# Ordering of the subset-maximum joins on the vector engine, within the pipelined sparse neighbour-max phase

A Trainium2 kernel in raw Bass, reviewed for correctness before it was run.

## The reference

~~~python
import numpy as np
import jax
import jax.numpy as jnp
def _softmax(x, axis=-1):
    return jax.nn.softmax(x, axis=axis)
def _gelu(x):
    return jax.nn.gelu(x, approximate=True)
def _silu(x):
    return jax.nn.silu(x)
def _sigmoid(x):
    return jax.nn.sigmoid(x)
def _layernorm(x, axis=-1, eps=1e-05):
    m = jnp.mean(x, axis=axis, keepdims=True)
    v = jnp.var(x, axis=axis, keepdims=True)
    return (x - m) / jnp.sqrt(v + eps)
def _scatter_add(tgt, idx, src, axis=0):
    return tgt.at[idx].add(src)
def _segment_sum(src, seg, n):
    return jax.ops.segment_sum(src, seg, n)
kernel_name = 'mk_adj_preln_d2_adj_r2_c76716'
def setup_inputs(seed: int=0):
    np.random.seed(seed)
    _w = jnp.asarray
    def _rec_inputs():
        import jax
        import jax.numpy as jnp
        _gk = jax.random.key(seed)
        x = -0.000929 + 1 * jax.random.normal(jax.random.fold_in(_gk, 1), (4096, 128), jnp.float32)
        _a = jax.random.bernoulli(jax.random.fold_in(_gk, 2), 0.00195312, (4096, 4096))
        _a = jnp.logical_or(_a, jnp.swapaxes(_a, -1, -2))
        _a = jnp.logical_or(_a, jnp.eye(4096, dtype=bool))
        adj = _a.astype(jnp.int32)
        return (x, adj)
    x, adj = _rec_inputs()
    def _L0_gnn_setup():
        import jax, jax.numpy as jnp
        import numpy as np
        from jax import lax
        N = 4096
        D = 128
        CHUNK = 128
        key = jax.random.key(seed)
        k1, k2 = jax.random.split(key)
        x = jax.random.normal(k1, (N, D), dtype=jnp.float32)
        adj = jax.random.randint(k2, (N, N), 0, 2, dtype=jnp.int32)
        return {'x': x, 'adj': adj}
    _L0_gnn_all = _L0_gnn_setup()
    _L0_gnn_in = {k: v for k, v in _L0_gnn_all.items() if k in ()}
    del _L0_gnn_all
    def _L1_gnn_setup():
        import jax, jax.numpy as jnp
        import numpy as np
        N = 4096
        D_IN = 128
        D_OUT = 128
        ALPHA = 0.2
        NEG = -9000000000000000.0
        key = jax.random.key(seed)
        k1, k2, k3, k4 = jax.random.split(key, 4)
        input = jax.random.normal(k1, (N, D_IN), dtype=jnp.float32)
        adj = jax.random.randint(k2, (N, N), 0, 2, dtype=jnp.int32)
        lim_w = 1.414 * np.sqrt(6.0 / (D_IN + D_OUT))
        W = jax.random.uniform(k3, (D_IN, D_OUT), jnp.float32, -lim_w, lim_w)
        lim_a = 1.414 * np.sqrt(6.0 / (2 * D_OUT + 1))
        a = jax.random.uniform(k4, (2 * D_OUT, 1), jnp.float32, -lim_a, lim_a)
        return {'input': input, 'adj': adj, 'W': W, 'a': a}
    _L1_gnn_all = _L1_gnn_setup()
    _L1_gnn_in = {k: v for k, v in _L1_gnn_all.items() if k in ('W', 'a')}
    del _L1_gnn_all
    return {'x': x, 'adj': adj, 'L1_gnn_W': _L1_gnn_in['W'], 'L1_gnn_a': _L1_gnn_in['a']}
def reference(x, adj, L1_gnn_W, L1_gnn_a):
    import jax
    import jax.numpy as jnp
    def _L0_gnn_ref(x, adj):
        import jax, jax.numpy as jnp
        import numpy as np
        from jax import lax
        N = 4096
        D = 128
        CHUNK = 128
        n, d = x.shape
        neg = jnp.finfo(x.dtype).min
        adj_chunks = adj.reshape(n // CHUNK, CHUNK, n)
        def step(carry, a):
            mask = a != 0
            masked = jnp.where(mask[:, :, None], x[None, :, :], neg)
            m = jnp.max(masked, axis=1)
            has_nbr = jnp.any(mask, axis=1)
            out = jnp.where(has_nbr[:, None], m, jnp.zeros((), x.dtype))
            return (carry, out)
        _, out = lax.scan(step, None, adj_chunks)
        return out.reshape(n, d)
    def _L1_gnn_ref(input, adj, W, a):
        import jax, jax.numpy as jnp
        import numpy as np
        N = 4096
        D_IN = 128
        D_OUT = 128
        ALPHA = 0.2
        NEG = -9000000000000000.0
        h = input @ W
        a1 = a[:D_OUT, 0]
        a2 = a[D_OUT:, 0]
        e = (h @ a1)[:, None] + (h @ a2)[None, :]
        e = jnp.where(e > 0, e, ALPHA * e)
        e = jnp.where(adj > 0, e, NEG)
        attention = jax.nn.softmax(e, axis=1)
        h_prime = attention @ h
        return jax.nn.elu(h_prime)
    h = jnp.maximum(_layernorm(x, axis=-1), 0.0)
    x = x + _L0_gnn_ref(h, adj)
    h = jnp.maximum(_layernorm(x, axis=-1), 0.0)
    x = x + _L1_gnn_ref(h, adj, L1_gnn_W, L1_gnn_a)
    return x
_drawn_inputs = setup_inputs
def setup_inputs(seed=0):
    import zlib
    import numpy as np
    out = dict(_drawn_inputs(seed))
    spreads = {}
    factors = {}
    for name, (base, spread) in spreads.items():
        noise = np.random.default_rng([zlib.crc32(name.encode()), seed]).standard_normal(out[name].shape)
        drawn = base * np.exp(spread * noise) if base else spread * noise
        out[name] = jnp.asarray(drawn.astype(out[name].dtype))
    for name, factor in factors.items():
        out[name] = (out[name] * factor).astype(out[name].dtype)
    return out
~~~

## The kernel before

This version failed with a data race:

~~~text
RaceCondition: Single-core race (core 0)
WRITE(keys) without proper synchronization with prior op READ(keys) which is DVE instruction #130, but this WRITE is only synchronized with DVE instructions through #129.
Prior Instruction I-6900 : DVE TensorTensor wait:S[subset_joined]>=3 out=[dt.float32@keys_set+7168:[[8192, 128], [1, 1024]]] in=[dt.float32@keys_set+4096:[[8192, 128], [1, 1024]], dt.float32@hs_set+384:[[4096, 128], [512, 8], [1, 128]]] op=AluOpType.max  update:S[subset_joined]++1
Current Instruction I-6910 : DVE TensorTensor wait:S[saved0]>=16 out=[dt.float32@keys_set+4096:[[8192, 128], [1, 1024]]] in=[dt.float32@hs_set:[[4096, 128], [512, 8], [1, 128]], dt.float32@hs_set+256:[[4096, 128], [512, 8], [1, 128]]] op=AluOpType.max  update:S[subset_joined]++1
~~~

Parts that the change does not touch are left out, as marked.

~~~python
import concourse.bass as bass
from concourse import mybir
from contextlib import ExitStack
F32, F16, BF16, I32 = mybir.dt.float32, mybir.dt.float16, mybir.dt.bfloat16, mybir.dt.int32
ALU, ACT, AX = mybir.AluOpType, mybir.ActivationFunctionType, mybir.AxisListType
P = 128
N = 4096
D = 128
C = N // P
TI = 512
TILES = N // TI
ROWS = TI // P
PAIR = 2
STEPS = C // PAIR
UNIT = 4
UNITS = STEPS // UNIT
UCOLS = UNIT * PAIR * P
W = PAIR * TI
MARK = 1024.0
HSCALE = 4096.0
QUAD = 4
SUBSETS = 1 << QUAD
GROUPS = C // QUAD
WORDS = GROUPS * P
SLOTS = 16
EPS = 1e-5
FAR = 2.0 ** 93
ALPHA = 0.2
def gnn_two_layers(nc, x, adj, w, a, out):
    ctx = ExitStack()
    with ctx:
        def sb(name, shape, dt, at=None):
            return (at or ctx).enter_context(nc.sbuf_tensor(name, shape, dt))
# ... lines 34 to 42 left out
        absent_rows = nc.dram_tensor("absent_rows", (N, N), BF16).ap()
        subset_max = nc.dram_tensor("subset_max", (SUBSETS * WORDS, D), F32).ap()
# ... lines 45 to 63 left out
def prepare(nc, x_rows, hs, h_hi, h_lo, ident_b, ident32, order_w, diff_i, diff, bit_w, word_i, word):
    ctx = ExitStack()
    with ctx:
        xs = ctx.enter_context(nc.sbuf_tensor("xs", [P, C, D], F32))
        stats = ctx.enter_context(nc.sbuf_tensor("ln1_stats", [P, C, 6], F32))
        mom = ctx.enter_context(nc.sbuf_tensor("ln1_mom", [P, C, 2], F32))
        std = ctx.enter_context(nc.sbuf_tensor("ln1_std", [P, C], F32))
        rstd = ctx.enter_context(nc.sbuf_tensor("ln1_rstd", [P, C], F32))
        eps = ctx.enter_context(nc.sbuf_tensor("ln1_eps", [P, 1], F32))
        sem = lambda name: ctx.enter_context(nc.semaphore(name))
# ... lines 74 to 76 left out
        G = C // 4
# ... lines 78 to 133 left out
def neighbour_max(nc, adj, absent_rows, subset_max, hs, h_hi, h_lo, ident_b, ident32, order_w, bit_w, word, best, left):
    ctx = ExitStack()
    with ctx:
        sb = lambda name, shape, dt: ctx.enter_context(nc.sbuf_tensor(name, shape, dt))
        ps = lambda name, shape, dt: ctx.enter_context(nc.psum_tensor(name, shape, dt))
        sem = lambda name: ctx.enter_context(nc.semaphore(name))
        ALL = TILES * STEPS
        LOADS = TILES * UNITS
        NG = 3
        LAG = 8
        RESTS = 6
# ... lines 145 to 152 left out
        entry = sb("entry", [P, C, SLOTS], I32)
        found = sb("found", [P, NG, SLOTS, D], F32)
        neg = sb("neg", [P, 1], F32)
        far = sb("far", [P, 1], F32)
        ones = sb("ones0", [P, P], F32)
        over = sb("over", [P, 2], F32)
        flag = sb("flag", [1, 1], I32)
        flip_ps = ps("flip_ps", [P, W], BF16)
        order_ps = ps("order_ps", [P, W], F32)
        pick_ps = [ps(f"pick_ps{i}", [P, W], F32) for i in range(2)]
        key_ps = ps("key_ps", [P, ROWS * P], F32)
        landed = [sem(f"landed{i}") for i in range(2)]
        kept = [sem(f"kept{i}") for i in range(2)]
        consts_made = sem("consts_made")
        mask_ready, flipped, edge_ready, ordered = sem("mask_ready"), sem("flipped"), sem("edge_ready"), sem("ordered")
        first_ready, rest_ready, picked, raised = sem("first_ready"), sem("rest_ready"), sem("picked"), sem("raised")
        digested, keyed, folded = sem("digested"), sem("keyed"), sem("folded")
        topped, entry_ready, reduced = sem("topped"), sem("entry_ready"), sem("reduced")
        gathered = [sem(f"gathered{i}") for i in range(NG)]
        joined, cleared = sem("subset_joined"), sem("subset_cleared")
        saved = [sem(f"saved{i}") for i in range(4)]
        saved_one = sem("saved_one")
        over_ready, summed, flag_ready = sem("over_ready"), sem("summed"), sem("flag_ready")
        again_in, again_flip, again_edge, again_sel, again_pick, again_max = (
            sem("again_" + e) for e in ("in", "flip", "edge", "sel", "pick", "max"))
        passed_pe, passed_dve, passed_sp = (sem("passed_" + e) for e in ("pe", "dve", "sp"))
        CHAINS = ((3, 1, 2), (7, 3, 4), (15, 7, 8), (11, 3, 8), (5, 1, 4), (13, 5, 8), (6, 2, 4), (14, 6, 8), (9, 1, 8), (10, 2, 8), (12, 4, 8))
        SINGLES = {1: 0, 2: 1, 4: 2, 8: 3}
        subset_rows = subset_max.rearrange("(m p g) d -> m p g d", p=P, g=GROUPS)
        one_of = lambda b: hs.rearrange("p (g b) d -> p b g d", b=QUAD)[:, b, :, :]
        spare = lambda i: keys[:, 1, i, :].rearrange("p (g d) -> p g d", d=D)
        slot_of = {m: i % 4 for i, (m, _, _) in enumerate(CHAINS)}
        many_of = lambda m: one_of(SINGLES[m]) if m in SINGLES else spare(slot_of[m])
        with nc.Block() as block:
            @block.sync
            def _(sp):
                def load(n):
                    q, u = n // UNITS, n % UNITS
                    sp.dma_start(stage[:, n % 2, :, :],
                                 adj[q * TI:(q + 1) * TI, u * UCOLS:(u + 1) * UCOLS].rearrange("(r p) j -> p r j", p=P)).then_inc(landed[n % 2], 16)
                def keep(n):
                    q, u = n // UNITS, n % UNITS
                    sp.dma_start(absent_rows[q * TI:(q + 1) * TI, u * UCOLS:(u + 1) * UCOLS].rearrange("(r p) j -> p r j", p=P),
                                 absent[:, n % 2, :, :]).then_inc(kept[n % 2], 16)
                load(0)
                load(1)
                for n in range(LOADS):
                    sp.wait_ge(mask_ready, (n + 1) * UNIT)
                    if n + 2 < LOADS:
                        load(n + 2)
                    keep(n)
                for i in range(2):
                    sp.wait_ge(kept[i], 16 * (LOADS // 2))
                sp.wait_ge(flag_ready, 1)
                redo = sp.value_load(flag[0:1, 0:1], min_val=0, max_val=1)
                with sp.If(redo > 0):
                    with sp.Fori(0, TILES) as q:
                        with sp.Fori(0, C) as c:
                            wait_apart(sp, again_flip, q * C + c + 1, passed_sp)
                            sp.dma_start(absent[:, 0, :, 0:P], absent_rows[bass.ds(q * TI, TI), bass.ds(c * P, P)].rearrange("(r p) j -> p r j", p=P)
                                         ).then_inc(again_in, 16)
                sp.end_ifs()
            @block.gpsimd
            def _(pool):
                for m, b in SINGLES.items():
                    nc.gpsimd.dma_start(subset_rows[m], one_of(b)).then_inc(saved_one, 16)
                for i, (m, part, bit) in enumerate(CHAINS):
                    pool.wait_ge(joined, i + 1)
                    nc.gpsimd.dma_start(subset_rows[m], spare(i % 4)).then_inc(saved[i % 4], 16)
                pool.wait_ge(saved[3], 32)
                nc.gpsimd.memset(spare(3), 0.0).then_inc(cleared, 1)
                pool.wait_ge(cleared, 1)
                nc.gpsimd.dma_start(subset_rows[0], spare(3)).then_inc(saved[3], 16)
                pool.wait_ge(saved_one, 64)
                for i in range(4):
                    pool.wait_ge(saved[i], 48)
                for n in range(C):
                    pool.wait_ge(entry_ready, n + 1)
                    if n >= NG:
                        pool.wait_ge(reduced, n - NG + 1)
                    for s in range(SLOTS):
                        nc.gpsimd.indirect_dma_start(found[:, n % NG, s, :], None, subset_max,
                                                     bass.IndirectOffsetOnAxis(entry[:, n, s:s + 1], 0)).then_inc(gathered[n % NG], 16)
            @block.scalar
            def _(act):
                def convert(g):
                    n, s = g // UNIT, g % UNIT
                    if s == 0:
                        act.wait_ge(landed[n % 2], 16 * (n // 2 + 1))
                        if n >= 2:
                            act.wait_ge(kept[n % 2], 16 * (n // 2))
                    nc.scalar.activation(absent[:, n % 2, :, s * PAIR * P:(s + 1) * PAIR * P],
                                         stage[:, n % 2, :, s * PAIR * P:(s + 1) * PAIR * P],
                                         ACT.Relu, scale=-FAR, bias=far[:, :]).then_inc(mask_ready, 1)
                def edges(g):
                    act.wait_ge(flipped, g + 1)
                    if g >= 2:
                        act.wait_ge(rest_ready, g - 1)
                    nc.scalar.activation(edge_t[:, g % 2, :], flip_ps[:, :], ACT.Relu, scale=-1.0, bias=1.0).then_inc(edge_ready, 1)
                def pick_first(g):
                    act.wait_ge(ordered, g + 1)
                    if g >= 2:
                        act.wait_ge(picked, g - 1)
                        act.wait_ge(rest_ready, g - 1)
                    nc.scalar.activation(first[:, g % 2, :], order_ps[:, :], ACT.Relu, scale=-1.0, bias=neg[:, :]).then_inc(first_ready, 1)
                act.wait_ge(consts_made, 1)
                for g in range(UNIT):
                    convert(g)
                edges(0)
                pick_first(0)
                edges(1)
                for g in range(ALL):
                    if g + 1 < ALL:
                        pick_first(g + 1)
                    if g + 2 < ALL:
                        edges(g + 2)
                    if g + UNIT < ALL:
                        convert(g + UNIT)
            @block.tensor
            def _(pe):
                def flip(g):
                    n, s = g // UNIT, g % UNIT
                    pe.wait_ge(mask_ready, g + 1)
                    if g >= 1:
                        pe.wait_ge(edge_ready, g)
                    for c in range(PAIR):
                        for r in range(ROWS):
                            last = nc.tensor.transpose(flip_ps[:, c * TI + r * P:c * TI + (r + 1) * P],
                                                       absent[:, n % 2, r, (s * PAIR + c) * P:(s * PAIR + c + 1) * P], ident_b[:, :])
                    last.then_inc(flipped, 1)
                def rank(g):
                    pe.wait_ge(edge_ready, g + 1)
                    if g >= 1:
                        pe.wait_ge(first_ready, g)
                    for c in range(PAIR):
                        last = nc.tensor.matmul(order_ps[:, c * TI:(c + 1) * TI], order_w[:, :], edge_t[:, g % 2, c * TI:(c + 1) * TI],
                                                start=True, stop=True)
                    last.then_inc(ordered, 1)
                def pick(g):
                    p = g % STEPS
                    pe.wait_ge(first_ready, g + 1)
                    if g >= 2:
                        pe.wait_ge(raised, g - 1)
                    for c in range(PAIR):
                        for part, h in enumerate((h_hi, h_lo)):
                            last = nc.tensor.matmul(pick_ps[g % 2][:, c * TI:(c + 1) * TI], h[:, p * PAIR + c, :],
                                                    first[:, g % 2, c * TI:(c + 1) * TI], start=part == 0, stop=part == 1)
                    last.then_inc(picked, 1)
                def digest(n, half):
                    if half == 0:
                        pe.wait_ge(rest_ready, 2 * n + 2)
                        if n >= 1:
                            pe.wait_ge(keyed, n)
                    for r in range(half * ROWS // 2, (half + 1) * ROWS // 2):
                        for b in range(QUAD):
                            g, c = 2 * n + b // PAIR, b % PAIR
                            last = nc.tensor.matmul(key_ps[:, r * P:(r + 1) * P], rest[:, g % RESTS, c * TI + r * P:c * TI + (r + 1) * P],
                                                    bit_w[:, b, :], start=b == 0, stop=b == QUAD - 1)
                    last.then_inc(digested, 1)
                flip(0)
                rank(0)
                flip(1)
                for g in range(ALL):
                    if g + 1 < ALL:
                        rank(g + 1)
                    if g + 2 < ALL:
                        flip(g + 2)
                    pick(g)
                    if g >= 2:
                        digest(g // 2 - 1, g % 2)
                for half in range(2):
                    digest(ALL // 2 - 1, half)
                pe.wait_ge(over_ready, 1)
                pe.wait_ge(keyed, ALL // 2)
                nc.tensor.matmul(key_ps[:, 0:1], ones[:, :], over[:, 1:2], start=True, stop=True).then_inc(summed, 1)
                pe.wait_ge(flag_ready, 1)
                redo = pe.value_load(flag[0:1, 0:1], min_val=0, max_val=1)
                pe.sem_inc(again_flip, 1)
                with pe.If(redo > 0):
                    with pe.Fori(0, TILES) as q:
                        with pe.Fori(0, C) as c:
                            wait_apart(pe, again_in, (q * C + c + 1) * 16, passed_pe)
                            for r in range(ROWS):
                                last = nc.tensor.transpose(flip_ps[:, r * P:(r + 1) * P], absent[:, 0, r, 0:P], ident_b[:, :])
                            last.then_inc(again_flip, 1)
                            with pe.Fori(0, P // 2) as e:
                                wait_apart(pe, again_sel, (q * C + c) * (P // 2) + e + 1, passed_pe)
                                for k in range(2):
                                    for part, h in enumerate((h_hi, h_lo)):
                                        last = nc.tensor.matmul(pick_ps[0][:, k * TI:(k + 1) * TI], h[:, bass.ds(c, 1), :].rearrange("p c d -> p (c d)"),
                                                                first[:, 0, k * TI:(k + 1) * TI], start=part == 0, stop=part == 1)
                                last.then_inc(again_pick, 1)
                pe.end_ifs()
            @block.vector
            def _(dve):
                V = nc.vector
                def join(i):
                    m, part, bit = CHAINS[i]
                    if i >= 4:
                        dve.wait_ge(saved[i % 4], 16 * (i // 4))
                    if part not in SINGLES:
                        dve.wait_ge(joined, i)
                    V.tensor_tensor(spare(i % 4), many_of(part), one_of(SINGLES[bit]), ALU.max).then_inc(joined, 1)
                def remain(g):
                    dve.wait_ge(first_ready, g + 1)
                    dve.wait_ge(edge_ready, g + 1)
                    if g >= RESTS:
                        dve.wait_ge(digested, 2 * ((g - RESTS) // 2 + 1))
                    V.tensor_tensor(rest[:, g % RESTS, :], edge_t[:, g % 2, :], first[:, g % 2, :], ALU.subtract).then_inc(rest_ready, 1)
                def take(g):
                    q, p = g // STEPS, g % STEPS
                    dve.wait_ge(picked, g + 1)
                    if p == 0:
                        V.tensor_scalar(acc[:, q % 2, :], pick_ps[g % 2][:, :], 0.0, None, ALU.max).then_inc(raised, 1)
                    else:
                        dve.wait_ge(raised, g)
                        V.tensor_tensor(acc[:, q % 2, :], pick_ps[g % 2][:, :], acc[:, q % 2, :], ALU.max).then_inc(raised, 1)
                def key(n):
                    q, g = n // GROUPS, n % GROUPS
                    if n == GROUPS:
                        for i in range(4):
                            dve.wait_ge(saved[i], 48)
                    dve.wait_ge(digested, 2 * n + 2)
                    V.scalar_tensor_tensor(out=keys[:, q % 2, :, g * P:(g + 1) * P], in0=key_ps[:, :].rearrange("p (r w) -> p r w", w=P), scalar=float(g),
                                           in1=word[:, :, :], op0=ALU.add, op1=ALU.add).then_inc(keyed, 1)
                def fold(q):
                    dve.wait_ge(raised, (q + 1) * STEPS)
                    V.tensor_tensor(best[:, q * TI:(q + 1) * TI], acc[:, q % 2, 0:TI], acc[:, q % 2, TI:W], ALU.max).then_inc(folded, 1)
                def search(n, i):
                    row = keys[:, n // ROWS % 2, n % ROWS, :]
                    if i == 0:
                        dve.wait_ge(keyed, (n // ROWS + 1) * GROUPS)
                        V.max(tops[:, n, 0:8], row).then_inc(topped, 1)
                    elif i == 1:
                        dve.wait_ge(topped, 3 * n + 1)
                        V.match_replace(out=row, in_to_replace=tops[:, n, 0:8], in_values=row, imm_value=-1.0).then_inc(topped, 1)
                    elif i == 2:
                        dve.wait_ge(topped, 3 * n + 2)
                        V.max(tops[:, n, 8:16], row).then_inc(topped, 1)
                    else:
                        dve.wait_ge(topped, 3 * n + 3)
                        V.tensor_copy(entry[:, n, :], tops[:, n, :]).then_inc(entry_ready, 1)
                def gather_max(n):
                    dve.wait_ge(gathered[n % NG], 16 * SLOTS * (n // NG + 1))
                    V.tensor_reduce(left[:, n, :], found[:, n % NG, :, :].rearrange("p s d -> p d s"), AX.X, ALU.max).then_inc(reduced, 1)
                V.memset(neg[:, :], 1.0 - MARK)
                V.memset(ones[:, :], 1.0)
                V.memset(far[:, :], FAR).then_inc(consts_made, 1)
                remain(0)
                for g in range(ALL):
                    q, p = g // STEPS, g % STEPS
                    if g + 1 < ALL:
                        remain(g + 1)
                    take(g)
                    if g < len(CHAINS):
                        join(g)
                    if g % 2 == 1 and g >= 3:
                        key(g // 2 - 1)
                    if p == 0 and q >= 1:
                        fold(q - 1)
                    at = g - 2
                    if at >= STEPS:
                        n, i = at // QUAD - STEPS // QUAD, at % QUAD
                        search(n, i)
                    at = g - LAG - STEPS
                    if at >= 3 and at % QUAD == 3:
                        gather_max(at // QUAD)
                key(ALL // 2 - 1)
                fold(TILES - 1)
                done = (ALL - 1 - LAG - STEPS - 3) // QUAD + 1
                for n in range(C - ROWS, C):
                    for i in range(4):
                        search(n, i)
                dve.wait_ge(entry_ready, C)
                V.tensor_reduce(over[:, 0:1], tops[:, :, SLOTS - 1], AX.X, ALU.max).then_inc(topped, 1)
                dve.wait_ge(topped, 3 * C + 1)
                V.tensor_scalar(over[:, 1:2], over[:, 0:1], float(WORDS), None, ALU.is_ge).then_inc(over_ready, 1)
                for n in range(done, C):
                    gather_max(n)
                dve.wait_ge(summed, 1)
                V.tensor_scalar(flag[:, :], key_ps[0:1, 0:1], 0.5, None, ALU.is_gt).then_inc(flag_ready, 1)
                dve.wait_ge(flag_ready, 1)
                redo = dve.value_load(flag[0:1, 0:1], min_val=0, max_val=1)
                with dve.If(redo > 0):
                    with dve.Fori(0, TILES) as q:
                        V.memset(acc[:, 0, :], 0.0).then_inc(again_max, 1)
                        with dve.Fori(0, C) as c:
                            wait_apart(dve, again_flip, q * C + c + 2, passed_dve)
                            V.tensor_scalar(edge_t[:, 0, 0:TI], flip_ps[:, 0:TI], 0.0, None, ALU.is_equal).then_inc(again_edge, 1)
                            wait_apart(dve, again_edge, q * C + c + 1, passed_dve)
                            with dve.Fori(0, P // 2) as e:
                                for k in range(2):
                                    last = V.tensor_scalar(first[:, 0, k * TI:(k + 1) * TI], edge_t[:, 0, 0:TI], ident32[:, bass.ds(e * 2 + k, 1)], None,
                                                           ALU.mult)
                                last.then_inc(again_sel, 1)
                                wait_apart(dve, again_pick, (q * C + c) * (P // 2) + e + 1, passed_dve)
                                wait_apart(dve, again_max, q * (C * (P // 2) + 2) + c * (P // 2) + e + 1, passed_dve)
                                V.tensor_tensor(acc[:, 0, :], pick_ps[0][:, :], acc[:, 0, :], ALU.max).then_inc(again_max, 1)
                        wait_apart(dve, again_max, q * (C * (P // 2) + 2) + C * (P // 2) + 1, passed_dve)
                        V.tensor_tensor(acc[:, 0, 0:TI], acc[:, 0, 0:TI], acc[:, 0, TI:W], ALU.max).then_inc(again_max, 1)
                        wait_apart(dve, again_max, q * (C * (P // 2) + 2) + C * (P // 2) + 2, passed_dve)
                        V.tensor_tensor(best[:, bass.ds(q * TI, TI)], best[:, bass.ds(q * TI, TI)], acc[:, 0, 0:TI], ALU.max)
                dve.end_ifs()
def project(nc, x_rows, w, a, ident32, best, left, x1, wh, score_t, score_s):
    ctx = ExitStack()
    with ctx:
        sb = lambda name, shape, dt: ctx.enter_context(nc.sbuf_tensor(name, shape, dt))
        ps = lambda name, shape, dt: ctx.enter_context(nc.psum_tensor(name, shape, dt))
        sem = lambda name: ctx.enter_context(nc.semaphore(name))
        h = sb("h1", [P, C, D], F32)
        h_t = sb("h1_t", [P, N], F32)
        w_sb = sb("w_sb", [P, D], F32)
        w_t = sb("w_t", [P, D], F32)
        a12 = sb("a12", [P, 2], F32)
        a_wide = sb("a_wide", [P, D + 1], F32)
        wa = sb("wa", [P, D + 1], F32)
        ones = sb("ones", [P, D], F32)
        stats, mom = sb("ln2_stats", [P, C, 6], F32), sb("ln2_mom", [P, C, 2], F32)
        std, rstd, eps = sb("ln2_std", [P, C], F32), sb("ln2_rstd", [P, C], F32), sb("ln2_eps", [P, 1], F32)
        RINGB = 7
        banks = [ps(f"bank{i}", [P, 512], F32) for i in range(RINGB)]
        small_ps = ps("small_ps", [P, 512], F32)
        wt_ps, wa_ps, s_ps = small_ps[:, 0:D], small_ps[:, D:2 * D + 1], small_ps[:, 3 * D:3 * D + C]
        HALVES = 2
        GR = C // 4
        GH, CH = GR // HALVES, C // HALVES
        x_in, w_in = [sem(f"x1_in{i}") for i in range(HALVES)], sem("w_in")
        put = sem("put")
        took = sem("took")
        small_put, small_took = sem("small_put"), sem("small_took")
        joined = sem("joined_max")
        x1_made, eps_made, wide_made, mom_made, std_made, h_made, step = (sem(n) for n in (
            "x1_made", "eps_made", "wide_made", "mom_made", "std_made", "h_made", "ln2_step"))
        group = lambda t, g: t[:, g * 512:(g + 1) * 512]
        with nc.Block() as block:
            @block.sync
            def _(sp):
                sp.dma_start(w_sb[:, :], w).then_inc(w_in, 16)
                sp.dma_start(a12[:, 0:1], a[0:D, :]).then_inc(w_in, 16)
                sp.dma_start(a12[:, 1:2], a[D:2 * D, :]).then_inc(w_in, 16)
                for i in range(HALVES):
                    sp.dma_start(x1[:, i * CH:(i + 1) * CH, :], x_rows[:, i * CH:(i + 1) * CH, :]).then_inc(x_in[i], 16)
            @block.tensor
            def _(pe):
                def bank(i):
                    before = i - RINGB
                    if 0 <= before < GR:
                        pe.wait_ge(joined, before + 1)
                    elif before >= GR:
                        pe.wait_ge(took, before - GR + 1)
                    return banks[i % RINGB]
                for g in range(GR):
                    to = bank(g)
                    for c in range(4):
                        last = nc.tensor.transpose(to[:, c * P:(c + 1) * P], best[:, (g * 4 + c) * P:(g * 4 + c + 1) * P], ident32[:, :])
                    last.then_inc(put, 1)
                    if g == 3:
                        pe.wait_ge(w_in, 48)
                        nc.tensor.transpose(wt_ps, w_sb[:, :], ident32[:, :]).then_inc(small_put, 1)
                        pe.wait_ge(small_took, 1)
                        pe.wait_ge(wide_made, 1)
                        nc.tensor.matmul(wa_ps, w_t[:, :], a_wide[:, :], start=True, stop=True).then_inc(small_put, 1)
                for g in range(GR):
                    to = bank(GR + g)
                    pe.wait_ge(h_made, g + 1)
                    for c in range(4):
                        last = nc.tensor.transpose(to[:, c * P:(c + 1) * P], h[:, g * 4 + c, :], ident32[:, :])
                    last.then_inc(put, 1)
                pe.wait_ge(small_took, 2)
                for g in range(GR):
                    to = bank(2 * GR + g)
                    pe.wait_ge(took, g + 1)
                    nc.tensor.matmul(to[:, :], wa[:, 0:D], group(h_t, g), start=True, stop=True).then_inc(put, 1)
                for c in range(C):
                    last = nc.tensor.matmul(s_ps[:, c:c + 1], h_t[:, c * P:(c + 1) * P], wa[:, D:D + 1], start=True, stop=True)
                last.then_inc(small_put, 1)
                for g in range(GR):
                    to = bank(3 * GR + g)
                    for c in range(4):
                        last = nc.tensor.matmul(to[:, c * P:(c + 1) * P], h_t[:, (g * 4 + c) * P:(g * 4 + c + 1) * P], w_sb[:, :],
                                                start=True, stop=True)
                    last.then_inc(put, 1)
            @block.scalar
            def _(act):
                act.wait_ge(small_put, 1)
                nc.scalar.activation(w_t[:, :], wt_ps, ACT.Copy).then_inc(small_took, 1)
                act.wait_ge(small_put, 2)
                nc.scalar.activation(wa[:, :], wa_ps, ACT.Copy).then_inc(small_took, 1)
                act.wait_ge(eps_made, 1)
                for i in range(HALVES):
                    act.wait_ge(mom_made, i + 1)
                    nc.scalar.activation(std[:, i * CH:(i + 1) * CH], mom[:, i * CH:(i + 1) * CH, 1], ACT.Sqrt, bias=eps[:, :]).then_inc(std_made, 1)
                for i in range(3 * GR):
                    g = i % GR
                    if i == 2 * GR:
                        act.wait_ge(small_put, 3)
                        nc.scalar.activation(score_s[:, :], s_ps, ACT.Copy)
                    act.wait_ge(put, GR + i + 1)
                    src = banks[(GR + i) % RINGB][:, :]
                    if i >= 2 * GR:
                        dst, src = wh[:, g * 4:(g + 1) * 4, 0:D], src.rearrange("p (c d) -> p c d", d=D)
# ... lines 554 to 606 left out
def attend(nc, absent_rows, out_rows, ident32, x1, wh, score_t, score_s):
    ctx = ExitStack()
    with ctx:
        sb = lambda name, shape, dt: ctx.enter_context(nc.sbuf_tensor(name, shape, dt))
        ps = lambda name, shape, dt: ctx.enter_context(nc.psum_tensor(name, shape, dt))
        sem = lambda name: ctx.enter_context(nc.semaphore(name))
        RING = 4
        GONE = 3
        HALF = N // 2
        GW = 1024
        GB = GW // P
        GROUPS = N // GW
        TURNS = 3
        BATCH = 4
        BATCHES = C // BATCH
# ... lines 622 to 764 left out
def kernel(x, adj, L1_gnn_W, L1_gnn_a):
# ... lines 766 to 770 left out
    for name, arr in (("x", x), ("adj", adj), ("w", L1_gnn_W), ("a", L1_gnn_a)):
        arr = np.ascontiguousarray(arr)
        arrays[name] = arr
        args.append(nc.dram_tensor(name, arr.shape, mybir.dt.from_np(arr.dtype), kind="ExternalInput").ap())
    out = nc.dram_tensor("out", (N, D), F32, kind="ExternalOutput").ap()
# ... lines 776 to 779 left out
~~~

## The change

The first layer takes a neighbour maximum. Within each chunk it picks the first neighbour by matmul, and it encodes the remaining neighbours as keys into a DRAM table of precomputed subset maxima. The table is built by a chain of eleven vector `max` operations, whose four scratch slots are borrowed from the second half of `keys`. The change makes every join after the first wait for all earlier joins, so a slot is rewritten only when earlier reads of it have finished. Key building, top-16 search and gathers stay software-pipelined across the same loop.

~~~diff
--- before.py
+++ after.py
@@ -349,9 +349,9 @@
                 def join(i):
                     m, part, bit = CHAINS[i]
                     if i >= 4:
                         dve.wait_ge(saved[i % 4], 16 * (i // 4))
-                    if part not in SINGLES:
+                    if i:
                         dve.wait_ge(joined, i)
                     V.tensor_tensor(spare(i % 4), many_of(part), one_of(SINGLES[bit]), ALU.max).then_inc(joined, 1)
                 def remain(g):
                     dve.wait_ge(first_ready, g + 1)
~~~

## The check

The check is the build for the chip, then a run in the instruction-level simulator with its race detector on. The run must end, and the outputs must be finite and agree with the reference within bounds. The ways it can end:

A. it passes
B. a data race: two accesses to the same memory (SBUF, PSUM or DRAM) that nothing orders, a PSUM bank conflict among them
C. a semaphore race: a wait that different increments can meet, or an increment or clear that is not ordered with a wait and can change what the wait sees
D. deadlock or hang: instructions wait on each other for ever, whether the build finds the cycle, the simulator stops, or the run times out
E. NaN or inf turns up in an output or on the way
F. wrong values: finite, but they differ from the reference by more than the check allows
G. a read of memory that was never written or still holds another tile's data, or an access out of bounds
H. the build refuses the kernel: no space, an operand or instruction that the hardware rules do not allow, or a check of the builder such as low-precision accumulation
I. the chip stops the program with an error

## The review, before the run

**The changed joins.** Join 3 reads slot 0 (`many_of(3)`), and join 4 rewrites slot 0. Previously join 4 waited only on `saved[0]`. `if i: dve.wait_ge(joined, i)` now makes join 4 wait for `joined >= 4`, which is join 3's own increment. The same wait covers join 5 over slot 1 (read by join 2) and join 8 over slot 0 (read by join 5). An explicit wait or drain is needed here: the race report of the version before refuses this same-engine write after a read. Each wait is met by earlier joins, so it cannot block.

**Slots against DMA.** `saved[0..2]` receive three DMAs each, reaching 48. `saved[3]` receives chains 3 and 7 and then the zero row, also 48. Rewrites wait for 16 and then 32. Pool's memset of `spare(3)` follows `joined >= 11` and `saved[3] >= 32`. Key 8, the first into `keys[:, 1]`, runs at g = 19 and waits for 48 on all four. Safe.

**Pipeline buffers.**
- `flip_ps` is guarded by `edge_ready >= g`, `order_ps` by `first_ready >= g`, `pick_ps` by `raised >= g-1`, and `key_ps` by `keyed >= n`.
- `edge_t` and `first` wait for `rest_ready`. PE's reads are covered by `ordered` and `picked`.
- `rest` waits for both halves of the matching digest.
- PSUM is 1+2+4+1 = 8 banks, with each bank's users ordered.
- `absent` and `stage` are guarded by `kept`, `landed`, `mask_ready` and the earlier `flipped` waits.
- `found` and `gathered` use three slots; 16 DMAs give 256 per use, matching `16 * SLOTS`.
- Keys rewritten at g = 16q+3 follow the last search read at g = 16q, ordered by `raised` in `take`.

**Numerics.** Keys are m*1024 + p*8 + g, at most 16383, exact in fp32 and within the table. All sixteen subset rows are written before any gather. Unused slots select rows of the zero subset, and h is nonnegative. About four leftover neighbours per row make the redo branch unlikely.

**The search schedule, least trusted.** In the loop, `at = g - 2` and `if at >= STEPS` call `search(at // QUAD - STEPS // QUAD, at % QUAD)`.
- STEPS = 16, QUAD = 4 and ALL = 8*16 = 128, so the last g is 127 and the last `at` is 125.
- That gives n = 31 - 4 = 27 and i = 1.
- The loop issues `at` = 16..125, which is 110 calls: rows 0..26 in full, plus steps 0 and 1 of row 27.
- The tail is `for n in range(C - ROWS, C)`, rows 28..31, which is 16 calls.
- The total is 126, while 32 rows need 128. `search(27, 2)` and `search(27, 3)` are issued nowhere.

The missing calls carry semaphore increments. Rows 0..26 add 81 to `topped` and row 27 adds 2, giving 83. In the tail, `search(28, 0)` waits only for `keyed >= 64`, which `key(63)` satisfies, and raises `topped` to 84. `search(28, 1)` then executes `dve.wait_ge(topped, 3 * n + 1)`, which is 85.

Only DVE increments `topped`, and its later instructions sit behind this wait, so it never passes. Pool is also stuck: `entry_ready` stays at 27 while the gather for n = 27 needs 28. PE stops at `over_ready`, and SP stops at `flag_ready`.

The earlier run stopped at join 4 (g = 4), so it never reached this tail. The loop up to there shows no unordered access, so the stall should be the first failure. The two-step delay needed a tail that also finishes row 27.

Chances: A 3%, B 5%, C 1%, D 86%, E 1%, F 2%, G 1%, H 1%, I 0%.

Forecast: D.

## The result

The version deadlocked.

~~~text
DeadlockException: Deadlock detected!
simulate(): machine quiescent with 17 timeline(s) still parked — deadlock:
  core 0 I-1749: parked on SemWait { wait: SyncWait { sync_type: semaphore, id: 128, ant_name: Some("entry_ready"), wait_mode: sem_ge_imm, wait_value: Some(28), wait_reg: None }, receive_overhead_ns: 8 }
  core 0 I-319: parked on SemWait { wait: SyncWait { sync_type: semaphore, id: 142, ant_name: Some("flag_ready"), wait_mode: sem_ge_imm, wait_value: Some(1), wait_reg: None }, receive_overhead_ns: 0 }
  core 0 I-6791: parked on SemWait { wait: SyncWait { sync_type: semaphore, id: 140, ant_name: Some("over_ready"), wait_mode: sem_ge_imm, wait_value: Some(1), wait_reg: None }, receive_overhead_ns: 12 }
  core 0 I-8201: parked on SemWait { wait: SyncWait { sync_type: semaphore, id: 127, ant_name: Some("topped"), wait_mode: sem_ge_imm, wait_value: Some(85), wait_reg: None }, receive_overhead_ns: 7 }
  core 0 I-8203: parked on DeviceAcquire { device: Engine { engine: DVE, component: WAIT_STAGE }, role: OTHER, parts: DeviceParts { mask: 65535, mode: 0 } }
  core 0 I-8205: parked on DeviceAcquire { device: Engine { engine: DVE, component: WAIT_STAGE }, role: OTHER, parts: DeviceParts { mask: 65535, mode: 0 } }
  core 0 I-8207: parked on DeviceAcquire { device: Engine { engine: DVE, component: WAIT_STAGE }, role: OTHER, parts: DeviceParts { mask: 65535, mode: 0 } }
  core 0 I-8209: parked on DeviceAcquire { device: Engine { engine: DVE, component: WAIT_STAGE }, role: OTHER, parts: DeviceParts { mask: 65535, mode: 0 } }
  core 0 I-8211: parked on DeviceAcquire { device: Engine { engine: DVE, component: WAIT_STAGE }, role: OTHER, parts: DeviceParts { mask: 65535, mode: 0 } }
  core 0 I-8213: parked on DeviceAcquire { device: Engine { engine: DVE, component: WAIT_STAGE }, role: OTHER, parts: DeviceParts { mask: 65535, mode: 0 } }
  core 0 I-8215: parked on DeviceAcquire { device: Engine { engine: DVE, component: WAIT_STAGE }, role: OTHER, parts: DeviceParts { mask: 65535, mode: 0 } }
  core 0 I-8217: parked on DeviceAcquire { device: Engine { engine: DVE, component: WAIT_STAGE }, role: OTHER, parts: DeviceParts { mask: 65535, mode: 0 } }
  core 0 I-8225: parked on DeviceAcquire { device: Engine { engine: DVE, component: ISSUE_QUEUE }, role: OTHER, parts: DeviceParts { mask: 65535, mode: 0 } }
  core 0 I-8356: parked on SemWait { wait: SyncWait { sync_type: semaphore, id: 97, ant_name: Some("barrier_Pool_Activation_PE_DVE_SP_release"), wait_mode: sem_ge_imm, wait_value: Some(1), wait_r
~~~

## The repair

A later version passed the same check. Against the failing version:

~~~diff
--- before.py
+++ after.py
@@ -134,19 +134,19 @@
 def neighbour_max(nc, adj, absent_rows, subset_max, hs, h_hi, h_lo, ident_b, ident32, order_w, bit_w, word, best, left):
     ctx = ExitStack()
     with ctx:
         sb = lambda name, shape, dt: ctx.enter_context(nc.sbuf_tensor(name, shape, dt))
         ps = lambda name, shape, dt: ctx.enter_context(nc.psum_tensor(name, shape, dt))
         sem = lambda name: ctx.enter_context(nc.semaphore(name))
         ALL = TILES * STEPS
         LOADS = TILES * UNITS
         NG = 3
-        LAG = 8
+        LAG = 10
         RESTS = 6
         stage = sb("stage", [P, 2, ROWS, UCOLS], I32)
         absent = sb("absent", [P, 2, ROWS, UCOLS], BF16)
         edge_t = sb("edge_t", [P, 2, W], F16)
         first = sb("first", [P, 2, W], F16)
         rest = sb("rest", [P, RESTS, W], F16)
         acc = sb("acc", [P, 2, W], F32)
         keys = sb("keys", [P, 2, ROWS, WORDS], F32)
         tops = sb("tops", [P, C, SLOTS], F32)
@@ -414,21 +414,20 @@
                     if at >= STEPS:
                         n, i = at // QUAD - STEPS // QUAD, at % QUAD
                         search(n, i)
                     at = g - LAG - STEPS
                     if at >= 3 and at % QUAD == 3:
                         gather_max(at // QUAD)
                 key(ALL // 2 - 1)
                 fold(TILES - 1)
                 done = (ALL - 1 - LAG - STEPS - 3) // QUAD + 1
-                for n in range(C - ROWS, C):
-                    for i in range(4):
-                        search(n, i)
+                for at in range(ALL - 2, ALL + STEPS):
+                    search((at - STEPS) // QUAD, at % QUAD)
                 dve.wait_ge(entry_ready, C)
                 V.tensor_reduce(over[:, 0:1], tops[:, :, SLOTS - 1], AX.X, ALU.max).then_inc(topped, 1)
                 dve.wait_ge(topped, 3 * C + 1)
                 V.tensor_scalar(over[:, 1:2], over[:, 0:1], float(WORDS), None, ALU.is_ge).then_inc(over_ready, 1)
                 for n in range(done, C):
                     gather_max(n)
                 dve.wait_ge(summed, 1)
                 V.tensor_scalar(flag[:, :], key_ps[0:1, 0:1], 0.5, None, ALU.is_gt).then_inc(flag_ready, 1)
                 dve.wait_ge(flag_ready, 1)
~~~

## Which parts matter

Each of these was run through the same check:

- only the part of the repair at lines 143 to 143 (from `LAG = 8`) of the failing version: deadlocked, as before
- only the part of the repair at lines 423 to 425 (from `for n in range(C - ROWS, C):`) of the failing version: passed the check

## Why

**The fault.** The in-loop search schedule and its tail do not meet. The loop runs `at = g - 2`, `if at >= STEPS:` and `n, i = at // QUAD - STEPS // QUAD, at % QUAD`. The tail is `for n in range(C - ROWS, C):` with all four steps of each row. With ALL = 128, STEPS = 16, QUAD = 4, C = 32 and ROWS = 4:

- The last trip is g = 127, so the last `at` is 125. That gives n = 31 - 4 = 27 and i = 1.
- The loop issues `at` = 16..125, which is 110 calls: rows 0..26 in full and steps 0 and 1 of row 27.
- The tail issues rows 28..31, which is 16 calls. The total is 126, where 32 rows need 128.
- `search(27, 2)` and `search(27, 3)` are never issued. One would have raised `topped`, the other `entry_ready`.

**How the message comes about.** Rows 0..26 raise `topped` by 81 and row 27 by 2, giving 83. After the loop, in DVE's code order, `key(ALL // 2 - 1)`, `fold(TILES - 1)` and `search(28, 0)` come next. `search(28, 0)` waits only on `keyed` and brings `topped` to 84.

`search(28, 1)` follows and executes `dve.wait_ge(topped, 3 * n + 1)`, which is 85. That is the printed wait on `topped`. Only DVE raises `topped`, and every remaining increment comes later in its stream than this wait. So nothing can release it. The DVE lines parked on `WAIT_STAGE` and `ISSUE_QUEUE` fit instructions queued behind it.

Three other waiters follow from this one:

- Pool, at n = 27, waits for `entry_ready` to reach 28. Only 27 rows finished, and the next step 3 in DVE's order is that of row 28, behind the blocked wait.
- PE waits for `over_ready`, which DVE raises after the whole tail.
- SP waits for `flag_ready`, which DVE raises later still.

**The joins.** `if i:` did what it was for. Join 4 rewrites slot 0, which join 3 reads, and it now waits for join 3's increment. The race report does not come back. That change does not cause the deadlock. The schedule lines are the same in the version before, but its race stopped it at join 4, so its tail was not run.

**The repair.** The tail becomes `for at in range(ALL - 2, ALL + STEPS):` with `search((at - STEPS) // QUAD, at % QUAD)`. It starts at 126, exactly where the loop stopped, which is n = 27 and i = 2. It ends at 143, which is n = 31 and i = 3. That is 18 calls, and 110 + 18 = 128. `topped` then stands at 84 before row 28's first step and 85 after it, so the wait is met. This is a cure: the missing second top-8 and the missing index copy of row 27 are now computed. Run alone, this part passed.

`LAG = 10` has nothing to do with the fault. Run alone, it deadlocked as before. Inside the loop it moves `gather_max(n)` from 6 to 8 trips after `search(n, 3)`, and `done` follows from LAG (26 becomes 25), so no row is lost either way.

**Not settled.** The tool text is cut: it announces 17 parked timelines and prints 14. It gives the wanted value of `topped`, not the value reached, so 84 is counted from code. Whether LAG = 10 brings any benefit is not shown.

## On a chip

Yes, it would also hang a chip: no instruction issued before DVE's wait for `topped` to reach 85 can supply the missing increment, so DVE never goes on and Pool, PE and SP wait behind it. This rests on the code's counts and on the Trainium skill's "Debugging Trainium Hangs", which lists unsatisfiable semaphore waits among the causes of kernel hangs; no chip run is shown.

## The review in hindsight

The review was right in letter, place and number. The step that decided it was evaluating both ends of the split schedule: "The total is 126, while 32 rows need 128. `search(27, 2)` and `search(27, 3)` are issued nowhere." It then carried the gap into `topped` (83, then 84, against 85) and into `entry_ready` (27 against 28). Both waits appear in the tool's message, and so do the predicted stops of PE and SP.

It also closed the changed line with slot numbers instead of stopping there. It noticed that the earlier race ended the run at join 4, so nothing past that point had been tested. Its closing remark, that the tail had to finish row 27 as well, is what the sufficient part of the repair does.

No real flaw shows. Its list of slot reuses leaves out join 10 over slot 2, which join 7 reads; the same wait covers it.

## What to carry to other kernels

When a pipelined loop issues a stage some trips late, work out the last (row, step) it reaches and check that the tail starts at the very next one; then compare the total number of calls with rows times steps. Waits with absolute targets such as `3 * n + 1` can turn one skipped call into a permanent stall. When an earlier version stopped early on a race, treat everything after that point as untested and count it again, even if the new change does not touch it.
